# A change to a kernel

A Trainium2 kernel in raw Bass. Each change is traced through the code before it is run; then its result is given, and at the end why.

## The inputs

The reference program's inputs, by name, type and shape:

~~~text
x: float32 [3125, 256]
src: int32 [103125]
dst: int32 [103125]
edge_attr_64: float32 [103125, 64]
edge_type_6: int32 [103125]
edge_weight1: float32 [103125, 1]
node_type_3: int32 [3125]
L0_gnn_Wk: float32 [3, 256, 256]
L0_gnn_bk: float32 [3, 256]
L0_gnn_Wq: float32 [3, 256, 256]
L0_gnn_bq: float32 [3, 256]
L0_gnn_Wv: float32 [3, 256, 256]
L0_gnn_bv: float32 [3, 256]
L0_gnn_Wa: float32 [3, 256, 256]
L0_gnn_ba: float32 [3, 256]
L0_gnn_rel_pri: float32 [6, 4]
L0_gnn_rel_att: float32 [6, 4, 64, 64]
L0_gnn_rel_msg: float32 [6, 4, 64, 64]
L0_gnn_skip: float32 [3]
L0_gnn_ln_g: float32 [3, 256]
L0_gnn_ln_b: float32 [3, 256]
L1_gnn_W_node: float32 [256, 128]
L1_gnn_b_node: float32 [128]
L1_gnn_W_edge: float32 [256, 128]
L1_gnn_b_edge: float32 [128]
L1_gnn_W_mlp: float32 [128, 256]
L1_gnn_b_mlp: float32 [256]
L2_gnn_W1: float32 [320, 256]
L2_gnn_b1: float32 [256]
L2_gnn_W2: float32 [256, 256]
L2_gnn_b2: float32 [256]
L2_gnn_Wg: float32 [320, 256]
L2_gnn_bg: float32 [256]
L2_gnn_gamma: float32 [256]
L2_gnn_beta: float32 [256]
L3_gnn_W1: float32 [256, 256]
L3_gnn_a_src1: float32 [8, 32]
L3_gnn_a_dst1: float32 [8, 32]
L3_gnn_b1: float32 [256]
L3_gnn_W2: float32 [256, 256]
L3_gnn_a_src2: float32 [8, 32]
L3_gnn_a_dst2: float32 [8, 32]
L3_gnn_b2: float32 [256]
~~~

## The kernel

This version passes the check below. Parts that the changes do not touch are left out, as marked.

~~~python
from contextlib import ExitStack
import concourse.bass as bass
from concourse import mybir
F32 = mybir.dt.float32
F32R = mybir.dt.float32r
BF16 = mybir.dt.bfloat16
I32 = mybir.dt.int32
ALU = mybir.AluOpType
ACT = mybir.ActivationFunctionType
AX = mybir.AxisListType
P = 128
D = 256
# ... lines 13 to 15 left out
RELS = 6
# ... lines 17 to 19 left out
U = 3
# ... lines 21 to 33 left out
START = 16
# ... lines 35 to 40 left out
    def turn(self):
        self.eng.sem_clear(self.sem)
        self.n = 0
# ... lines 44 to 49 left out
def gnn(nc, a, out, n_nodes, n_edges):
# ... lines 51 to 56 left out
    GROUPS = NS // U
    TURNS = GROUPS // 2
# ... lines 59 to 114 left out
    iota_row = sb(top, "iota_row", [P, P])
# ... lines 116 to 132 left out
    def prepare():
        with Stage(("consts", "stats_ready", "t_ready", "red_ready", "row_ready", "lo_ready",
# ... lines 135 to 179 left out
            with nc.Block() as block:
# ... lines 181 to 229 left out
                def _(dve):
# ... lines 231 to 240 left out
                    v.tensor_copy(iota_row[:, :], row128_i[:, :])
# ... lines 242 to 416 left out
    def typed_tables():
        with Stage(("masks", "hm", "hT_ps", "hT", "qkv", "kv", "kvT_ps", "kvT", "rel", "rel_a", "rel_v",
                    "weights_ready", "hot", "stored", "link_dve", "zeroed", "b_ready"), ("w_in", "types_in", "b_in", "rel_in", "k_out")) as st:
# ... lines 420 to 425 left out
            DK = D // H0
            rel = st.sb("rel", [P, 2, 2, RELS, DK])
# ... lines 428 to 444 left out
            with nc.Block() as block:
# ... lines 446 to 450 left out
                def _(sp):
# ... lines 452 to 463 left out
                    for h in range(H0):
                        half = slice((h % 2) * 64, (h % 2) * 64 + 64)
                        for n, w in enumerate(("rel_att", "rel_msg")):
                            sp.dma_start(rel[half, n, h // 2, :, :],
# ... lines 468 to 481 left out
                def _(act):
# ... lines 483 to 485 left out
                    def types(b):
                        nc.scalar.copy(hot3[:, :], type_rows[:, ds(b * P, P)]).then_inc(S["hot"], 1)
                    def finish_block(b, ahead):
                        if ahead:
# ... lines 490 to 495 left out
                        for n in range(2):
                            act.wait_ge(S["rel"], START + 4 * b + 2 * n + 1)
# ... lines 498 to 506 left out
                def _(dve):
# ... lines 508 to 525 left out
                    for c in range(2):
                        last = v.tensor_tensor(rel[:, 0, c, :, :], rel[:, 0, c, :, :],
# ... lines 528 to 531 left out
                    link(v.tensor_tensor(mine[:, :, :], type_f[:, :].unsqueeze(2).to_broadcast(wide),
                                         iota_row[:, 0:RELS].unsqueeze(1).to_broadcast(wide), ALU.is_equal))
                    link(v.tensor_scalar(other[:, :, :], mine[:, :, :], -1.0, BIG, ALU.add, ALU.mult))
                    def finish_block(b, ahead):
# ... lines 536 to 538 left out
                        if ahead:
                            mask_turned(b + 1)
                        dve.wait_ge(S["stored"], START + b)
                        for n in range(2):
                            dve.wait_ge(S["rel"], START + 4 * b + 2 * n + 2)
# ... lines 544 to 549 left out
                def _(pe):
# ... lines 551 to 556 left out
                    def finish_block(b, ahead):
                        pe.wait_ge(S["hT"], START + b + 1)
                        pe.wait_ge(S["kvT"], START + b)
                        for lo, hi in ((0, 512), (512, 3 * D)):
# ... lines 561 to 564 left out
                            pe.wait_ge(S["hot"], START + b + 1)
# ... lines 566 to 568 left out
                        if ahead:
# ... lines 570 to 575 left out
                        for n in range(2):
                            for c in range(2):
                                pe.wait_ge(S["rel_v" if c else "rel_a"], START + 2 * b + n)
                                for y in range(2):
                                    half = slice(y * DK, (y + 1) * DK)
                                    last = nc.tensor.matmul(psR[c][:, y * 512:y * 512 + RELS * DK], kvT[half, 2 * n + c, :],
                                                            rel[half, n, c, :, :].rearrange("p r d -> p (r d)"),
                                                            start=True, stop=True)
                                last.then_inc(S["rel"], 1)
# ... lines 585 to 607 left out
    def slot_rows_in(eng, slot, i):
        eng.wait_ge(slot_landed[slot], 16 * SLOTS * (i + 1 + TURNS * group_passes[0]))
# ... lines 610 to 630 left out
    def blocks_of(eng, row, count=1):
        _, values = nc.values_load_multi_w_load_instructions(
            work[0:1, ds(row, count), 2:4], engines=[eng.engine], min_val=0, max_val=NS * NB,
            skip_runtime_bounds_check_because=BOUNDED)
        return [(values[2 * n], values[2 * n + 1]) for n in range(count)]
    def block_number(b):
        return nc.s_assert_within(b, 0, NB - 1, skip_runtime_bounds_check_because=BOUNDED)
    def dst_of(s):
        return dst_rel[:, ds(s * SLOTS + SLOTS, SLOTS)]
    def one_hot(out, rel, columns=None):
        return nc.vector.tensor_tensor(out, rel.unsqueeze(2).to_broadcast([P, SLOTS, P]),
                                       (iota_row[:, :] if columns is None else columns).unsqueeze(1).to_broadcast([P, SLOTS, P]), ALU.is_equal)
    def gather_groups(pool, S, table, idx, rows, stage_idx, freed, lead, read, per_group):
        nc.gpsimd.tensor_copy(stage_idx[:, 0, :], idx[:, 0:U * SLOTS]).then_inc(S["idx_staged"], 1)
        with pool.Fori(0, TURNS) as i:
# ... lines 646 to 666 left out
    def typed_pass():
# ... lines 668 to 670 left out
        WT = 2 * UT * H0
        BACK = WT + T_LANES
        with Stage(("idx_staged", "hotrow", "expanded", "x_hotrow", "x_expanded", "expand_read", "rows_read", "scored",
                    "to_scan_ps", "deltas", "exped", "totalled", "back_ps", "messages", "onehot", "x_onehot", "summed",
# ... lines 675 to 682 left out
            hot = st.sb("hot", [P, UT, SLOTS, P])
            xhot = st.sb("xhot", [P, SLOTS, P])
# ... lines 685 to 697 left out
            rel = st.sb("rel", [P, SLOTS])
# ... lines 699 to 733 left out
            with nc.Block() as block:
                @block.gpsimd
                def _(pool):
# ... lines 737 to 739 left out
                    def group(q, g):
                        pool.wait_ge(S["idx_staged"], START + q + 1)
                        for u in range(UT):
                            slot = UT * g + u
                            pool.wait_ge(S["summed"], START + UT * q + u - 4)
                            hold(pool, held)
                            for j in range(SLOTS):
                                pool.indirect_dma_start(
                                    out=rows[:, slot, j, :], out_offset=None, in_=kv_table,
                                    in_offset=bass.IndirectOffsetOnAxis(ap=stage_idx[:, g, u * SLOTS + j:u * SLOTS + j + 1], axis=0),
                                ).then_inc(typed_landed[slot], 16)
                    PER_TURN = T_SLOTS // UT
                    stage(0, 0)
                    with pool.Fori(0, T_TURNS) as i:
                        for g in range(PER_TURN):
                            q = PER_TURN * i + g
                            group(q, g)
# ... lines 757 to 759 left out
                    group(T_GROUPS, 0)
                @block.sync
                def _(sp):
# ... lines 763 to 803 left out
                    def group(q, first=False):
                        for u in range(UT):
                            s = UT * (q + 1) + u
                            extra_query_rows(s)
                            sp.wait_ge(S["rows_read"], START + s + 1)
                            hold(sp, held)
                            dst_rows(s + UT, u)
                            sp.wait_ge(S["expanded"], START + 2 * s + 2)
                            hold(sp, held)
                            query_rows(s + UT, u)
                            if u == 0:
                                sp.wait_ge(S["totalled"], START + q + 1)
                                hold(sp, held)
                                penalties(q + 1)
                                if not first:
                                    store(q - 1, 1)
                        store(q, 0)
# ... lines 821 to 835 left out
                    group(0, True)
                    with sp.Fori(1, T_GROUPS) as q:
                        group(q)
# ... lines 839 to 853 left out
                def _(dve):
# ... lines 855 to 877 left out
                    def extra_hots(q, u):
# ... lines 879 to 881 left out
                        with dve.If(more):
                            x0, x1 = extras_typed(dve, s + 1)
                            link(v.tensor_scalar(rel[:, :], minus_rel[:, ds(s * SLOTS, SLOTS)], -1.0, None, ALU.mult))
                            with dve.Fori(x0, x1) as x:
# ... lines 886 to 888 left out
                                link(v.tensor_scalar(rel[:, :], rel[:, :], -float(P), None, ALU.add))
                                one_hot(xhot[:, :, :], rel[:, :]).then_inc(S["x_onehot"], 1)
                                dve.wait_ge(S["x_onehot"], START + x + 1)
# ... lines 892 to 911 left out
                    def edge_weights(q):
# ... lines 913 to 924 left out
                        weights = back_view()[:, :, 0:WT]
                        link(v.reciprocal(total[:, :, :], total[:, :, :]))
                        link(v.tensor_tensor(weights, weights, total[:, :, :], ALU.mult))
                    def messages(slot, u):
                        for half in range(2):
                            at = (half * UT + u) * H0
                            values = rows[:, slot, half * HALF:(half + 1) * HALF, D:2 * D].rearrange("p j (h d) -> p j h d", h=H0)
                            last = v.tensor_tensor(values, values, back_view()[:, :, at:at + H0].unsqueeze(3).to_broadcast(
                                [P, HALF, H0, D // H0]), ALU.mult)
                        last.then_inc(S["messages"], 1)
                    def group(q, g, turn, first=False):
                        slot = UT * g
                        ahead_slot = (slot + UT) % T_SLOTS
                        ahead_turn = turn + (slot + UT) // T_SLOTS
                        link.turn()
                        segment_maxima(q)
                        edge_scores(q + 1, 0, ahead_slot, ahead_turn, (0,))
                        if not first:
                            extra_hots(q - 1, 1)
                        segment_totals(q)
                        edge_scores(q + 1, 0, ahead_slot, ahead_turn, (1,))
                        edge_weights(q)
                        messages(slot, 0)
                        extra_hots(q, 0)
                        link(edge_scores(q + 1, 1, ahead_slot + 1, ahead_turn))
                        spread_types(q + 1)
                        messages(slot + 1, 1)
# ... lines 952 to 959 left out
                    group(0, 0, 0, True)
                    with dve.Fori(0, T_TURNS - 1) as i:
                        for g in range(PER_TURN):
                            group(PER_TURN * i + g + 1, (g + 1) % PER_TURN, i + (g + 1) // PER_TURN)
                    for q in range(PER_TURN * (T_TURNS - 1) + 1, T_GROUPS):
                        group(q, q % PER_TURN, q // PER_TURN)
# ... lines 966 to 968 left out
                def _(act):
# ... lines 970 to 981 left out
                    def make_hot(q, u):
# ... lines 983 to 985 left out
                        for j in range(SLOTS):
                            last = nc.scalar.activation(hot[:, u, j, :], iota_row[:, :], ACT.Square,
                                                        bias=minus_rel[:, ds(s * SLOTS + j, 1)])
                        link(last)
                        nc.scalar.activation(hot[:, u, :, :], hot[:, u, :, :], ACT.Relu, bias=ones_col[:, :],
                                             scale=-1.0).then_inc(S["onehot"], 1)
# ... lines 992 to 1027 left out
                    def group(q, first=False):
                        make_extra_hotrows(q + 1, 0)
                        exponentials(q)
                        if not first:
                            take_sums(q - 1, 1)
                        make_extra_hotrows(q + 1, 1)
                        for u in range(UT):
                            make_hot(q, u)
                        for u in range(UT):
                            make_hotrow(q + 2, u, 16 * q + 48)
                        take_sums(q, 0)
# ... lines 1039 to 1043 left out
                    group(0, True)
                    TURN = 1
                    with act.Fori(0, (T_GROUPS - 1) // TURN) as i:
                        for g in range(TURN):
                            group(TURN * i + g + 1)
                    for q in range((T_GROUPS - 1) // TURN * TURN + 1, T_GROUPS):
                        group(q)
                    take_sums(T_GROUPS - 1, 1)
                @block.tensor
                def _(pe):
# ... lines 1054 to 1086 left out
                    def scatter(q, u, slot):
                        s = UT * q + u
                        more = more_of(pe, s + 1)
                        pe.wait_ge(S["messages"], START + s + 1)
                        pe.wait_ge(S["onehot"], START + s + 1)
                        pe.wait_ge(S["opened"], START + s - 1)
                        sum_up(psM[u], hot[:, u, :, :], slot).then_inc(S["summed"], 1)
                        with pe.If(more):
                            x0, x1 = extras_typed(pe, s + 1)
                            pe.wait_ge(S["opened"], START + s + 1)
                            hold(pe, held)
                            with pe.Fori(x0, x1) as x:
                                pe.wait_ge(S["x_onehot"], START + x + 1)
                                pe.wait_ge(S["x_opened"], START + x)
                                sum_up(psM[u], xhot, slot).then_inc(S["x_summed"], 1)
                            pe.wait_ge(S["x_opened"], START + x1)
                            hold(pe, held)
# ... lines 1104 to 1111 left out
                    def turn_back(q):
                        pe.wait_ge(S["totalled"], START + q + 1)
                        pe.wait_ge(S["messages"], START + UT * q)
# ... lines 1115 to 1121 left out
                    def group(q, g, before):
                        turn_scores(q)
                        expand(q + 1, 0)
                        if before is not None:
                            scatter(q - 1, 1, UT * before + 1)
                        turn_back(q)
                        expand(q + 1, 1)
                        scatter(q, 0, UT * g)
# ... lines 1130 to 1133 left out
                    group(0, 0, None)
                    with pe.Fori(0, T_TURNS - 1) as i:
                        for g in range(PER_TURN):
                            group(PER_TURN * i + g + 1, (g + 1) % PER_TURN, g)
                    for q in range(PER_TURN * (T_TURNS - 1) + 1, T_GROUPS):
                        group(q, q % PER_TURN, (q - 1) % PER_TURN)
                    scatter(T_GROUPS - 1, 1, UT * ((T_GROUPS - 1) % PER_TURN) + 1)
    def typed_combine():
        G = H0 * RELS
        with Stage(("flags", "flag_rows", "coefs", "coef_cols", "comb", "hot", "summed", "added", "link_dve", "link_act",
                    "acted"), ("loads", "values", "node_in")) as st:
            S = st.sem
            SIDES = 4
# ... lines 1147 to 1156 left out
            hot = st.sb("hot", [NS, 2, SIDES, P])
# ... lines 1158 to 1160 left out
            with nc.Block() as block:
# ... lines 1162 to 1188 left out
                def _(dve):
# ... lines 1190 to 1238 left out
                    for b in range(NB):
                        if b >= 2:
                            dve.wait_ge(S["summed"], START + b - 1)
                        for side in range(SIDES):
                            last = v.tensor_scalar(hot[:, b % 2, side, :], iota_row[0:NS, :], nodes[:, side, b:b + 1], None, ALU.is_equal)
                        last.then_inc(S["hot"], 1)
# ... lines 1245 to 1252 left out
                def _(pe):
# ... lines 1254 to 1262 left out
                    for b in range(NB):
                        pe.wait_ge(S["hot"], START + b + 1)
                        if b >= 2:
                            pe.wait_ge(S["added"], START + b - 1)
                        for side in range(SIDES):
                            last = nc.tensor.matmul(psM[b % 2][:, 0:SUM_W], hot[:, b % 2, side, :], comb[:, side, :],
# ... lines 1269 to 1273 left out
    def weighted_pass(table):
        with Stage(("idx_staged", "onehot", "x_onehot", "summed", "x_summed", "x_added", "added", "link_dve")) as st:
# ... lines 1276 to 1278 left out
            rel = st.sb("rel", [P, SLOTS])
            hot = st.sb("hot", [P, U, SLOTS, P])
            xhot = st.sb("xhot", [P, SLOTS, P])
            psM = [st.ps(f"psM{n}", [P, 512]) for n in range(2)]
            psZ = st.ps("psZ", [P, 512])
            with nc.Block() as block:
# ... lines 1285 to 1288 left out
                def _(dve):
                    v = nc.vector
                    link = Link(dve, S["link_dve"])
                    def make_hot(s, n):
                        for j in range(SLOTS):
                            last = v.tensor_scalar(hot[:, n, j, :], iota_row[:, :], dst_rel[:, ds(s * SLOTS + SLOTS + j, 1)],
                                                   weight[:, ds(s * SLOTS + j, 1)], ALU.is_equal, ALU.mult)
                        last.then_inc(S["onehot"], 1)
# ... lines 1297 to 1299 left out
                    with dve.Fori(0, TURNS) as i:
                        for n in range(2 * U):
# ... lines 1302 to 1309 left out
                            with dve.If(more):
                                dve.wait_ge(S["added"], START + s + 1)
                                hold(dve, held)
                                link(v.tensor_copy(rel[:, :], dst_of(s)))
                                with dve.Fori(x0, x1) as x:
                                    link.turn()
                                    link(v.tensor_scalar(rel[:, :], rel[:, :], -float(P), None, ALU.add))
                                    for j in range(SLOTS):
                                        last = v.tensor_scalar(xhot[:, j, :], iota_row[:, :], rel[:, j:j + 1],
                                                               weight[:, ds(s * SLOTS + j, 1)], ALU.is_equal, ALU.mult)
                                    last.then_inc(S["x_onehot"], 1)
# ... lines 1321 to 1325 left out
                def _(pe):
# ... lines 1327 to 1330 left out
                    with pe.Fori(0, TURNS) as i:
                        for n in range(2 * U):
                            s = 2 * U * i + n
                            x0, x1, _, more = work_of(pe, s + 1)
                            pe.wait_ge(S["onehot"], START + s + 1)
                            slot_rows_in(pe, n, i)
                            pe.wait_ge(S["added"], START + s - 1)
                            sum_up(psM[n % 2], hot[:, n % U, :, :], n).then_inc(S["summed"], 1)
                            with pe.If(more):
                                with pe.Fori(x0, x1) as x:
                                    pe.wait_ge(S["x_onehot"], START + x + 1)
                                    pe.wait_ge(S["x_added"], START + x)
                                    sum_up(psZ, xhot, n).then_inc(S["x_summed"], 1)
    def edge_mlp_pass():
        with Stage(("onehot", "x_onehot", "pre_ps", "pre", "gate", "rT_ps", "rT", "core", "msg", "summed", "added", "x_summed",
# ... lines 1346 to 1354 left out
            rel = st.sb("rel", [P, SLOTS])
            hot = st.sb("hot", [P, SLOTS, P])
            xhot = st.sb("xhot", [P, SLOTS, P])
# ... lines 1358 to 1371 left out
            with nc.Block() as block:
# ... lines 1373 to 1391 left out
                def _(dve):
                    v = nc.vector
                    link = Link(dve, S["link_dve"])
                    for tile in (table_tile, pre, gate, rT, msg, hot, NODE, psC[0], psC[1]):
# ... lines 1396 to 1400 left out
                    with dve.Fori(0, PAIRS) as i:
                        for u in range(2):
# ... lines 1403 to 1405 left out
                            for k in range(HALF):
# ... lines 1407 to 1424 left out
                                if k == 0:
                                    dve.wait_ge(S["summed"], START + s)
                                    hold(dve, held)
                                    link(v.tensor_copy(rel[:, :], dst_of(s - 1)))
                                    one_hot(hot[:, :, :], rel[:, :]).then_inc(S["onehot"], 1)
                                if k == HALF - 1:
# ... lines 1431 to 1434 left out
                                    with dve.If(more):
                                        with dve.Fori(x0, x1) as x:
                                            link.turn()
                                            link(v.tensor_scalar(rel[:, :], rel[:, :], -float(P), None, ALU.add))
                                            one_hot(xhot[:, :, :], rel[:, :]).then_inc(S["x_onehot"], 1)
# ... lines 1440 to 1473 left out
                def _(pe):
# ... lines 1475 to 1486 left out
                    with pe.Fori(0, PAIRS) as i:
                        for u in range(2):
                            s = 2 * i + u
                            x0, x1, _, more = work_of(pe, s)
                            for k in range(HALF):
# ... lines 1492 to 1518 left out
                                if k == LATE:
                                    pe.wait_ge(S["msg"], START + SLOTS * s + 2 * LATE)
                                    pe.wait_ge(S["onehot"], START + s + 1)
                                    pe.wait_ge(S["added"], START + s)
                                    pe.wait_ge(S["x_added"], START + x0)
                                    sum_up(psM, hot, 1 - u).then_inc(S["summed"], 1)
                                if k == HALF - 1:
                                    with pe.If(more):
                                        with pe.Fori(x0, x1) as x:
                                            pe.wait_ge(S["x_onehot"], START + x + 1)
                                            pe.wait_ge(S["added"], START + s + 1)
                                            pe.wait_ge(S["x_added"], START + x)
                                            sum_up(psM, xhot, 1 - u).then_inc(S["x_summed"], 1)
    def normed(act, out_tile, b, scale=None, bias=None):
        return nc.scalar.activation(out_tile, X[:, block_of(b), :].squeeze(1), ACT.Relu, bias=nmr[:, ds(b, 1)], scale=rstd[:, ds(b, 1)])
    def finish_typed():
        with Stage(("prep", "sk", "tm", "tT_ps", "tT", "trans", "h", "mixed", "var", "std", "norm_ready", "normed",
                    "hot", "affine", "affine_used", "link_dve"), ("w_in",)) as st:
# ... lines 1537 to 1562 left out
            with nc.Block() as block:
# ... lines 1564 to 1574 left out
                def _(act):
# ... lines 1576 to 1578 left out
                    with act.Fori(0, NB) as b:
# ... lines 1580 to 1584 left out
                        nc.scalar.copy(hot3[:, :], type_rows[:, ds(b * P, P)]).then_inc(S["hot"], 1)
# ... lines 1586 to 1591 left out
                    with act.Fori(0, NB) as b:
                        act.wait_ge(S["affine"], START + b)
                        nc.scalar.copy(hot3[:, :], type_rows[:, ds(b * P, P)]).then_inc(S["hot"], 1)
# ... lines 1595 to 1642 left out
                def _(pe):
                    pe.wait_ge(S["w_in"], 16 * 8)
                    with pe.Fori(0, NB) as b:
# ... lines 1646 to 1654 left out
                        pe.wait_ge(S["hot"], START + b + 1)
                        nc.tensor.matmul(psY[:, 0:D], hot3[:, :], ba[:, :], start=False,
                                         stop=True).then_inc(S["trans"], 1)
                    with pe.Fori(0, NB) as b:
                        pe.wait_ge(S["hot"], START + NB + b + 1)
# ... lines 1660 to 1912 left out
    def gat_pass(layer, dst_split):
        with Stage(("idx_staged", "scored", "hotrow", "expanded", "x_hotrow", "x_expanded", "to_scan_ps",
                    "scanned", "back_ps", "diffed", "weights", "messages", "msg_cols", "onehot", "summed", "delta", "factors",
                    "combined", "rows_read", "zeroed", "x_onehot", "x_summed", "x_delta", "x_factors", "x_combined", "link_dve", "link_act"),
# ... lines 1917 to 1921 left out
            dst_row = st.sb("dst_row", [P, U, SUPER], I32)
            hotrow = st.sb("hotrow", [P, U, SLOTS, P], F32R)
            xhotrow = st.sb("xhotrow", [P, SLOTS, P], F32R)
            hot = st.sb("hot", [P, U, SLOTS, P])
            xhot = st.sb("xhot", [P, SLOTS, P])
            msg = st.sb("msg", [P, 2, SLOTS, MSG_W])
            pens = st.sb("pens", [LANES, 2, 2, SUPER], BF16)
            seg = st.sb("seg", [LANES, SUPER])
            et = st.sb("et", [P, SLOTS, U, H3])
            diff = st.sb("diff", [P, 2, SLOTS, U, H3])
            zeros = st.sb("zeros", [P, 2], F32R)
            rel = st.sb("rel", [P, SLOTS])
            absent = st.sb("absent", [P, 1])
            dm = st.sb("dm", [P, H3])
            low = st.sb("low", [P, 2, H3])
            fx = st.sb("fx", [P, 2, H3])
            part = st.sb("part", [P, GAT_W])
            mark = st.sb("mark", [P, 1])
            best = st.sb("best", [P, NB, H3])
            psE = st.ps("psE", [P, 512])
            psX = st.ps("psX", [P, SUPER])
            psU = st.ps("psU", [P, 512])
# ... lines 1944 to 1949 stand in the diff
            def group_view(tile):
                return tile[:, 0:SLOTS * LANES].rearrange("p (j u h) -> p j u h", j=SLOTS, u=U)
            with nc.Block() as block:
                @block.gpsimd
                def _(pool):
                    gather_groups(pool, S, g_table[layer - 1], src_idx, rows, stage_idx, S["messages"], 5, S["scored"], 1)
                @block.sync
                def _(sp):
                    by_super = a["dst_row"].rearrange("(s e) -> s e", e=SUPER)
                    def dst_rows(s, u):
                        sp.dma_start(dst_row[:, u, :], by_super[ds(s, 1), :].squeeze(0).partition_broadcast(P)
                                     ).then_inc(S[f"dst{u}"], 16)
                    def penalties(q, g):
                        for u in range(U):
                            sp.dma_start(pens[u * H3:(u + 1) * H3, g, :, :],
                                         pen_table[ds(U * q + u, 1), 0:2, :].squeeze(0).partition_broadcast(H3)
                                         ).then_inc(S[f"pens{g}"], 16)
                    def group_rows(q):
                        for u in range(U):
                            dst_rows(U * q + u, u)
                    group_rows(0)
                    for g in range(2):
# ... lines 1972 to 1976 left out
                    with sp.Fori(0, TURNS - 1) as i:
                        for g in range(2):
                            q = 2 * i + g
                            sp.wait_ge(S["rows_read"], START + q + 2)
                            group_rows(q + 2)
                            sp.wait_ge(S["scanned"], START + q + 2)
                            penalties(q + 3, 1 - g)
                    for u in range(U):
                        sp.wait_ge(S[f"dst{u}"], 16 * GROUPS)
                    sp.wait_ge(S["pens0"], 16 * U * TURNS + 16 * U)
                    sp.wait_ge(S["pens1"], 16 * U * TURNS)
                @block.vector
                def _(dve):
                    v = nc.vector
                    link = Link(dve, S["link_dve"])
                    def edge_scores(i, g):
                        q = 2 * i + g
                        for u in range(U):
                            slot_rows_in(dve, U * g + u, i)
                        dve.wait_ge(S["expanded"], START + U * q + U)
                        link(v.tensor_tensor(et[:, :, :, :], split_view(0),
                                             rows[:, U * g:U * g + U, :, D:GAT_W].rearrange("p u j h -> p j u h"), ALU.add))
                        link(v.tensor_tensor(et[:, :, :, :], split_view(1), et[:, :, :, :], ALU.add))
# ... lines 2000 to 2006 stand in the diff
                        link(v.tensor_scalar(absent[:, :], sums[:, MSG_W - 1:MSG_W], -RAISE, None, ALU.add))
                        v.scalar_tensor_tensor(dm[:, :], found, absent[:, :], best_b, ALU.add, ALU.subtract).then_inc(count, 1)
                        v.scalar_tensor_tensor(best_b, found, absent[:, :], best_b, ALU.add, ALU.max)
                    def add_scaled(sums, b, count):
                        at = NODE[:, ds(b, 1), :].squeeze(1).rearrange("p (h c) -> p h c", h=H3)
                        wide = [P, H3, HW3]
                        v.tensor_tensor(part[:, :].rearrange("p (h c) -> p h c", h=H3),
                                        sums[:, 0:GAT_W].rearrange("p (h c) -> p h c", h=H3),
                                        fx[:, 1, :].unsqueeze(2).to_broadcast(wide), ALU.mult)
                        link(v.tensor_tensor(at, at, fx[:, 0, :].unsqueeze(2).to_broadcast(wide), ALU.mult))
                        v.tensor_tensor(at, at, part[:, :].rearrange("p (h c) -> p h c", h=H3), ALU.add).then_inc(count, 1)
                    def combine(s, n, ahead, ahead_u, block):
# ... lines 2019 to 2025 stand in the diff
                            raise_max(psZ, b, S["x_delta"])
                            dve.wait_ge(S["x_factors"], START + x + 1)
                            add_scaled(psZ, b, S["x_combined"])
                            dve.wait_ge(S["x_combined"], START + x + 1)
                            hold(dve, held)
                        link.turn()
                        with dve.If(more):
                            link(v.tensor_copy(rel[:, :], dst_of(s)))
                            next_block()
                        link.turn()
                        dve.wait_ge(S["summed"], START + s + 1)
                        raise_max(psM[n], block_number(b0), S["delta"])
                        make_hot(ahead, ahead_u)
                        dve.wait_ge(S["factors"], START + s + 1)
                        add_scaled(psM[n], block_number(b0), S["combined"])
                        with dve.If(more):
                            x0, x1 = extras_of(dve, s + 1)
                            with dve.If(more - 1):
                                with dve.Fori(x0, x1 - 1) as x:
                                    link.turn()
                                    take_extra(x, x0)
# ... lines 2047 to 2050 left out
                    def messages(i, g, u):
                        slot = U * g + u
                        s = 6 * i + slot
                        n = slot % 2
                        dve.wait_ge(S["summed"], START + s - 1)
                        v.tensor_tensor(msg[:, n, :, GAT_W:GAT_W + H3], group_view(psW)[:, :, u, :],
                                        first[:, ds(s * SLOTS, SLOTS)].unsqueeze(2).to_broadcast([P, SLOTS, H3]), ALU.mult)
                        if u == 0:
                            dve.wait_ge(S["weights"], START + 2 * i + g + 1)
                        v.tensor_tensor(
                            msg[:, n, :, 0:GAT_W].rearrange("p j (h c) -> p j h c", h=H3)[:, :, :, 0:HW3 - 1],
                            rows[:, slot, :, 0:D].rearrange("p j (h c) -> p j h c", h=H3),
                            group_view(psU)[:, :, u, :].unsqueeze(3).to_broadcast([P, SLOTS, H3, HW3 - 1]),
                            ALU.mult).then_inc(S["messages"], 1)
                    def segment_maxima(i, g):
                        q = 2 * i + g
                        dve.wait_ge(S[f"pens{g}"], 16 * U * i + 16 * U)
                        dve.wait_ge(S["to_scan_ps"], START + q + 1)
                        hold(dve, held)
                        link(v.tensor_tensor_scan(lanes, pens[:, g, 0, :], lanes, -BIG, ALU.add, ALU.max))
                        v.tensor_tensor_scan(seg[:, ::-1], pens[:, g, 1, ::-1], psX[0:LANES, ::-1], -BIG, ALU.add,
                                             ALU.max).then_inc(S["scanned"], 1)
                    def differences(i, g):
                        q = 2 * i + g
# ... lines 2075 to 2116 stand in the diff
                    def rows_one_hot(out, u, b):
                        flat = out.rearrange("n j p -> n (j p)")
                        link(nc.scalar.activation(flat, dst_row[:, u, :], ACT.Square, bias=minus_node[:, ds(b, 1)]))
                        return nc.scalar.activation(flat, flat, ACT.Relu, bias=ones_col[:, :], scale=-1.0)
                    def make_hotrow(q, u):
                        s = U * q + u
                        (b0, _), = blocks_of(act, s + 1)
                        link.turn()
                        act.wait_ge(S[f"dst{u}"], 16 * q + 16)
                        act.wait_ge(S["expanded"], START + s - 2)
                        hold(act, held)
                        rows_one_hot(hotrow[:, u, :, :], u, block_number(b0)).then_inc(S["hotrow"], 1)
                    def make_extra_hotrows(q):
                        for u in range(U):
                            (b0, more), = blocks_of(act, U * q + u + 1)
                            with act.If(more):
                                x0, x1 = extras_of(act, U * q + u + 1)
                                with act.Fori(x0, x1) as x:
                                    link.turn()
                                    act.wait_ge(S["x_expanded"], START + x)
                                    hold(act, held)
                                    rows_one_hot(xhotrow[:, :, :], u, block_number(b0 + 1 + x - x0)).then_inc(S["x_hotrow"], 1)
                            link.turn()
                        nc.scalar.copy(mark[:, :], ones_col[:, :]).then_inc(S["rows_read"], 1)
                    def factors(delta, turn, count):
                        link.turn()
                        act.wait_ge(delta, turn)
                        nc.scalar.activation(low[:, 0, :], dm[:, :], ACT.Relu)
                        link(nc.scalar.activation(low[:, 1, :], dm[:, :], ACT.Relu, scale=-1.0))
                        nc.scalar.activation(fx[:, :, :], low[:, :, :], ACT.Exp, scale=-1.0).then_inc(count, 1)
                    def make_factors(s):
                        (_, more), = blocks_of(act, s + 1)
                        factors(S["delta"], START + s + 1, S["factors"])
                        with act.If(more):
                            x0, x1 = extras_of(act, s + 1)
                            with act.Fori(x0, x1) as x:
                                factors(S["x_delta"], START + x + 1, S["x_factors"])
                    def message_columns(i, g, u):
                        slot = U * g + u
                        s = 6 * i + slot
                        act.wait_ge(S["combined"], START + s - 1)
                        hold(act, held)
                        nc.scalar.activation(msg[:, slot % 2, :, MSG_W - 1], first[:, ds(s * SLOTS, SLOTS)], ACT.Copy, scale=RAISE)
                        nc.scalar.activation(
                            msg[:, slot % 2, :, 0:GAT_W].rearrange("p j (h c) -> p j h c", h=H3)[:, :, :, HW3 - 1],
                            diff[:, g, :, u, :], ACT.Exp).then_inc(S["msg_cols"], 1)
# ... lines 2163 to 2168 stand in the diff
                        s = 6 * i + U * g
                        message_columns(i, g, 0)
                        message_columns(i, g, 1)
                        make_factors(s)
                        if ahead:
                            make_hotrow(q + 2, 0)
                        message_columns(i, g, 2)
# ... lines 2176 to 2186 stand in the diff
                        for u in range(U):
                            make_hotrow(q, u)
                        make_extra_hotrows(q)
                    weights(0, 0)
                    with act.Fori(0, TURNS - 1) as i:
                        for g in range(2):
                            group(i, g, True)
                    for g in range(2):
                        group(TURNS - 1, g, False, g == 1)
                @block.tensor
                def _(pe):
                    def expand(q, u):
                        s = U * q + u
                        (b0, more), = blocks_of(pe, s + 1)
                        def bring(onehots, b, fresh):
                            for j in range(SLOTS):
                                at = (j * U + u) * 2 * H3
                                last = nc.tensor.matmul(psE[:, at:at + 2 * H3], onehots[:, j, :],
                                                        dst_split[:, ds(b, 1), :, :].rearrange("p b n h -> p (b n h)"), start=(fresh and j == 0),
                                                        stop=True, skip_group_check=True)
                            return last
                        pe.wait_ge(S["hotrow"], START + s + 1)
# ... lines 2209 to 2223 left out
                    def scatter(s, u, n):
                        pe.wait_ge(S["messages"], START + s + 1)
                        pe.wait_ge(S["msg_cols"], START + s + 1)
                        pe.wait_ge(S["onehot"], START + s + 1)
                        pe.wait_ge(S["combined"], START + s - 1)
                        sum_up(psM[n], hot[:, u, :, :], n).then_inc(S["summed"], 1)
                    def scatter_extra(s, n):
                        (_, more), = blocks_of(pe, s + 1)
                        with pe.If(more):
                            x0, x1 = extras_of(pe, s + 1)
                            with pe.Fori(x0, x1) as x:
                                pe.wait_ge(S["x_onehot"], START + x + 1)
                                pe.wait_ge(S["x_combined"], START + x)
                                sum_up(psZ, xhot, n).then_inc(S["x_summed"], 1)
                    def turn_scores(q):
                        pe.wait_ge(S["scored"], START + q + 1)
                        for j in range(SLOTS):
                            last = nc.tensor.transpose(psX[0:LANES, j * P:(j + 1) * P],
                                                       et[:, j, :, :].rearrange("p u h -> p (u h)"), ident[:, :])
                        last.then_inc(S["to_scan_ps"], 1)
                    def turn_back(q):
                        pe.wait_ge(S["scanned"], START + q + 1)
                        hold(pe, held)
                        for j in range(SLOTS):
                            last = nc.tensor.transpose(psW[:, j * LANES:(j + 1) * LANES], seg[:, j * P:(j + 1) * P],
                                                       ident[0:LANES, 0:LANES])
                        last.then_inc(S["back_ps"], 1)
                    def group(i, g, next_scores, next_rows):
# ... lines 2252 to 2265 stand in the diff
                                expand(q + 2, u)
                    pe.wait_ge(S["zeroed"], START + 1)
                    for u in range(U):
                        expand(0, u)
                    turn_scores(0)
                    turn_back(0)
                    for u in range(U):
                        expand(1, u)
                    with pe.Fori(0, TURNS - 1) as i:
                        for g in range(2):
                            group(i, g, True, True)
                    group(TURNS - 1, 0, True, False)
                    group(TURNS - 1, 1, False, False)
    def gat_normalise(layer, last_layer):
        with Stage(("link_dve", "done"), ("w_in", "stored")) as st:
            S = st.sem
            bb = st.sb("bb", [P, D])
            inv = st.sb("inv", [P, NB, H3])
            heads = head_sums()
            by_head = X[:, :, :].rearrange("p b (h c) -> p b h c", h=H3)
            bias = bb[:, :].rearrange("p (h c) -> p h c", h=H3).unsqueeze(1).to_broadcast([P, NB, H3, HW3 - 1])
# ... lines 2287 to 2385 left out
~~~

## The check

Each version is built for the chip and then run in the instruction-level simulator with its race detector on. The run must end, and the outputs must be finite and agree with the reference within bounds. A version can fail by a data race, a semaphore race, a deadlock, NaN or inf, wrong values, a read of memory that it has not written, or a refusal by the build. The simulator fills memory that was never written with NaN and refuses most reads of bytes that still belong to an earlier tile.

## Change 1, to the kernel above

~~~diff
--- before.py
+++ after.py
@@ -1944,6 +1944,7 @@
             psW = st.ps("psW", [P, 512])
             psM = [st.ps(f"psM{n}", [P, 512]) for n in range(2)]
             psZ = st.ps("psZ", [P, 512])
+            columns = psU[:, 512 - P:512]
             lanes = psX[0:LANES, :]
             def split_view(n):
                 return psE[:, 0:SLOTS * U * 2 * H3].rearrange("p (j u n h) -> p j u n h", j=SLOTS, u=U, n=2)[:, :, :, n, :]
@@ -2000,7 +2001,7 @@
                         v.scalar_tensor_tensor(et[:, :, :, :], et[:, :, :, :], 0.2, et[:, :, :, :], ALU.mult,
                                                ALU.max).then_inc(S["scored"], 1)
                     def make_hot(s, u):
-                        one_hot(hot[:, u, :, :], dst_of(s)).then_inc(S["onehot"], 1)
+                        one_hot(hot[:, u, :, :], dst_of(s), columns).then_inc(S["onehot"], 1)
                     def raise_max(sums, b, count):
                         best_b = best[:, ds(b, 1), :].squeeze(1)
                         found = sums[:, GAT_W:GAT_W + H3]
@@ -2019,7 +2020,7 @@
                         b0, more = block
                         def next_block():
                             link(v.tensor_scalar(rel[:, :], rel[:, :], -float(P), None, ALU.add))
-                            one_hot(xhot[:, :, :], rel[:, :]).then_inc(S["x_onehot"], 1)
+                            one_hot(xhot[:, :, :], rel[:, :], columns).then_inc(S["x_onehot"], 1)
                         def take_extra(x, x0):
                             b = block_number(b0 + 1 + x - x0)
                             dve.wait_ge(S["x_summed"], START + x + 1)
@@ -2075,42 +2076,39 @@
                         dve.wait_ge(S["back_ps"], START + q + 1)
                         hold(dve, held)
                         v.tensor_tensor(diff[:, g, :, :, :], et[:, :, :, :], group_view(psW), ALU.subtract).then_inc(S["diffed"], 1)
-                    def first_half(i, g, ahead):
+                    def early_messages(i, g):
+                        messages(i, g, 0)
+                        messages(i, g, 1)
+                    def group(i, g, ahead, blocks):
                         s = 6 * i + U * g
-                        link.turn()
-                        messages(i, g, 0)
-                        blocks = blocks_of(dve, s + 1, U)
                         if ahead:
                             dve.wait_ge(S["diffed"], START + 2 * i + g + 1)
                             edge_scores(i + g, 1 - g)
-                        messages(i, g, 1)
                         combine(s, g % 2, s + U, 0, blocks[0])
                         messages(i, g, 2)
-                        return blocks
-                    def second_half(i, g, ahead, blocks):
-                        s = 6 * i + U * g
                         if ahead:
                             segment_maxima(i + g, 1 - g)
                         combine(s + 1, (g + 1) % 2, s + U + 1, 1, blocks[1])
                         if ahead:
                             differences(i + g, 1 - g)
                         combine(s + 2, g % 2, s + U + 2, 2, blocks[2])
+                        if ahead:
+                            early_messages(i + g, 1 - g)
                     v.memset(NODE[:, :, :], 0.0)
                     v.memset(best[:, :, :], -BIG)
                     v.memset(zeros[:, :].bitcast(F32), 0.0).then_inc(S["zeroed"], 1)
+                    link(v.tensor_copy(columns, iota_row[:, :]))
                     for u in range(U):
                         make_hot(u, u)
                     edge_scores(0, 0)
                     segment_maxima(0, 0)
                     differences(0, 0)
+                    early_messages(0, 0)
                     with dve.Fori(0, TURNS - 1) as i:
                         for g in range(2):
-                            blocks = first_half(i, g, True)
-                            second_half(i, g, True, blocks)
-                    blocks = first_half(TURNS - 1, 0, True)
-                    second_half(TURNS - 1, 0, True, blocks)
-                    blocks = first_half(TURNS - 1, 1, False)
-                    second_half(TURNS - 1, 1, False, blocks)
+                            group(i, g, True, blocks_of(dve, 6 * i + U * g + 1, U))
+                    group(TURNS - 1, 0, True, blocks_of(dve, 6 * TURNS - 5, U))
+                    group(TURNS - 1, 1, False, blocks_of(dve, 6 * TURNS - 2, U))
                 @block.scalar
                 def _(act):
                     link = Link(act, S["link_act"])
@@ -2163,6 +2161,7 @@
                     def weights(i, g):
                         act.wait_ge(S["diffed"], START + 2 * i + g + 1)
                         hold(act, held)
+                        act.wait_ge(S["onehot"], START + 6 * i + U * g + U)
                         nc.scalar.activation(group_view(psU), diff[:, g, :, :, :], ACT.Exp).then_inc(S["weights"], 1)
                     def group(i, g, ahead, last=False):
                         q = 2 * i + g
@@ -2176,11 +2175,11 @@
                         if ahead:
                             make_hotrow(q + 2, 1)
                         make_factors(s + 1)
-                        if not last:
-                            weights(i + g, 1 - g)
                         if ahead:
                             make_hotrow(q + 2, 2)
                         make_factors(s + 2)
+                        if not last:
+                            weights(i + g, 1 - g)
                         if ahead:
                             make_extra_hotrows(q + 2)
                     for q in range(2):
@@ -2252,14 +2251,14 @@
                         q = 2 * i + g
                         s = 6 * i + U * g
                         scatter(s, 0, g % 2)
-                        scatter_extra(s, g % 2)
+                        scatter(s + 1, 1, (g + 1) % 2)
                         if next_scores:
                             turn_scores(q + 1)
-                        scatter(s + 1, 1, (g + 1) % 2)
-                        scatter_extra(s + 1, (g + 1) % 2)
+                        scatter_extra(s, g % 2)
                         scatter(s + 2, 2, g % 2)
                         if next_scores:
                             turn_back(q + 1)
+                        scatter_extra(s + 1, (g + 1) % 2)
                         scatter_extra(s + 2, g % 2)
                         if next_rows:
                             for u in range(U):
~~~

### Trace

1. Hunks in order.
- `columns = psU[:, 512 - P:512]`: a view of psU columns 384 to 511.
- `make_hot` and `next_block`: `one_hot` takes `columns` from PSUM instead of `iota_row`.
- DVE body: `first_half`/`second_half` become `early_messages` plus `group`. One `link.turn()` is removed. `blocks_of` moves to the call.
- DVE prologue: adds `link(v.tensor_copy(columns, ...))` and `early_messages(0, 0)`.
- ACT `weights`: adds a wait on `onehot`. In `group`, `weights` moves behind `make_factors(s + 2)`.
- PE `group`: `scatter(s + 1)` comes before `turn_scores`, and the `scatter_extra` calls come later.

2. Do the new columns overlap the weights in psU? `split_view` needs `SLOTS * U * 2 * H3` <= 512 columns of psE, so `SLOTS * LANES`, with LANES covering U * H3, is at most 256. The weights end below column 384. `columns` is written in the prologue under a `link` before `make_hot(0, 0)`. The bytes are disjoint and initialised.

3. Is the operand legal? `one_hot` is a DVE `tensor_tensor` with `rel` or `dst_rel` in SBUF and `columns` in PSUM. The Trainium skill's PSUM page allows VectorE at most one tensor input from PSUM, and there is exactly one. The output is fp32 in SBUF.

4. Bank conflict: ACT writes psU in `weights` while DVE may read `columns` in the same bank. For group q+1 the new wait is `START + 3(q+1) + 3` = START+3q+6. The prologue gives 3 one-hots and each group 3 more, so after group q the count is 3q+6, reached by `make_hot` in `combine(s + 2)`. With q=0 that is 6: correct.

5. `next_block` can run after that `make_hot` inside the extras loop and its one-hot raises `x_onehot`, not `onehot`. ACT, however, first runs `make_factors(s + 2)`, which waits for every `x_delta` of s+2. The last `x_delta` follows `x_summed`, which follows PE's wait on `x_onehot`. So every read of `columns` is complete before `weights`. On the other side, `early_messages` touches psU only behind `dve.wait_ge(S["weights"], ...)`; its first instruction reads psW. The bank is ordered.

6. PE order, group q, s=3q. `scatter(s+1)` needs messages s+2 (early), msg_cols s+2 (ACT, after combined START+s), onehot s+2 and combined START+s: all available from group q-1. `turn_scores(q+1)` needs scored q+2, produced at the head of the DVE group. `scatter_extra(s)` then serves `combine(s)`. `scatter(s+2)` needs messages s+3 and msg_cols s+3, both after `combine(s)`. `turn_back` needs scanned q+2, which DVE gives before `combine(s+1)`. The extras of s+1 follow. This has no cycle among engines.

7. Buffer reuse. `messages(q+1, 0)` rewrites the msg half of s+1, and `messages(q+1, 1)` the half of s+2. DVE has consumed their extras inside `combine` by then. ACT's `message_columns` for these comes after `make_factors` of the same supers. psW is rewritten by `turn_back(q+1)` only after scanned q+2, behind `messages(i, g, 2)` on DVE. `edge_scores(q+1)` has already waited for the rows of q+1. These hold.

8. The removed `link.turn()`. Printed: `turn` does `self.eng.sem_clear(self.sem)` and `self.n = 0`. So `n` is the build-time count that mirrors the semaphore, and a link waits for that count. The call's own lines are left out, but `n` reset together with the clear has no other printed use. Does the first link of the loop body still match on each trip?

9. Count through the prologue: `columns` copy 1, `edge_scores(0, 0)` two links → 3, `segment_maxima(0, 0)` one → 4. `make_hot`, `differences` and `early_messages` make none and turn nothing. So the loop body is built with n=4.

10. Body, g=0: `blocks_of`, the wait on `diffed`, then `edge_scores(i, 1)`. Its two links are built with targets 5 and 6. None of these contains a turn; the next `link.turn()` is in `combine(s, ...)`, after them.

11. First trip, i=0: the semaphore holds 4, rises to 5 and then 6. Both waits pass. `combine(s)` clears.

12. End of the body, g=1, `combine(s + 2)`: the turn before `dve.wait_ge(S["summed"], ...)` clears to 0; `raise_max` links once and `add_scaled` once → 2. Its last lines are left out. `segment_maxima` links after `combine(s)` with a build-time count although the extras are data dependent, so a closing turn to 0 is likely. Without extras the value is therefore 0 or 2; nothing on the printed lines restores 4. `early_messages` adds no link.

13. Second trip, i=1: the first `tensor_tensor` of `edge_scores(1, 1)` raises the semaphore to 1 (or 3), and DVE waits for 5. Only DVE's own link instructions raise `link_dve`, and the next one stands behind this wait. DVE stops for ever. In the version before, `link.turn()` at the head of `first_half` reset n and the semaphore on every trip, so the waits were 1 and 2.

14. The others follow: `scored` stays at START+3 after the first trip's two groups, so PE's `turn_scores(3)`, waiting for START+4, never passes. For g=1 inside the body the build count follows a turn in `combine`, so only the loop head is wrong. The fault needs at least two trips of `Fori(0, TURNS - 1)`; the value of TURNS is not printed, but a hardware loop with a peeled last turn points to many.

15. Weighing: the riskiest new access, `columns` beside the weights in one bank, is closed by the `onehot` wait and `make_factors(s + 2)`. The lost `link.turn()` does not depend on the schedule and is met on the second loop trip. The forecast is a hang of the vector queue on its own link semaphore. The remaining doubt lies in the unprinted lines of the link call and the end of `combine`.

Verdict before the run: it deadlocks (chance of passing: 8 in 100).

### Result

The version deadlocked.

~~~text
DeadlockException: Deadlock detected!
simulate(): machine quiescent with 26 timeline(s) still parked — deadlock:
  core 0 I-11172: parked on SemWait { wait: SyncWait { sync_type: semaphore, id: 193, ant_name: Some("st17_scored"), wait_mode: sem_ge_reg, wait_value: None, wait_reg: Some("Pool_tmp_11169") }, receive_overhead_ns: 8 }
  core 0 I-11525: parked on SemWait { wait: SyncWait { sync_type: semaphore, id: 219, ant_name: Some("st17_link_dve"), wait_mode: sem_ge_imm, wait_value: Some(5), wait_reg: None }, receive_overhead_ns: 7 }
  core 0 I-13921: parked on SemWait { wait: SyncWait { sync_type: semaphore, id: 179, ant_name: Some("st17_delta"), wait_mode: sem_ge_reg, wait_value: None, wait_reg: Some("Activation_tmp_13918") }, receive_overhead_ns: 8 }
  core 0 I-15483: parked on SemWait { wait: SyncWait { sync_type: semaphore, id: 193, ant_name: Some("st17_scored"), wait_mode: sem_ge_reg, wait_value: None, wait_reg: Some("PE_tmp_15480") }, receive_overhead_ns: 29 }
[cut]
~~~

## Trying a fix

Steps 8 to 13 found it: I-11525 is the vector queue's wait on "st17_link_dve" for 5, the first link of `edge_scores` in the loop body, built after four prologue links. The waits on "st17_scored" and "st17_delta" follow. The repair restores `link.turn()` at the head of `group`.

~~~diff
--- before.py
+++ after.py
@@ -2082,4 +2082,5 @@
                     def group(i, g, ahead, blocks):
                         s = 6 * i + U * g
+                        link.turn()
                         if ahead:
                             dve.wait_ge(S["diffed"], START + 2 * i + g + 1)
~~~

Each group now clears `link_dve` and the build-time count together, so the two links of `edge_scores` wait for 1 and 2 on every trip. The clear stands behind links already awaited, as in `first_half` before. The risk is a fault that the first stop hid: the shared bank of `columns`, the later `scatter_extra` calls or the early messages. Recounted, their waits close; only left-out lines leave doubt. Chance of passing: 85 in 100.

The patched version passed the check.

The run confirms that the turn restored at the head of `group` cures the fault; the patched version was not run on a chip. It gives up no part of the change: the early messages, `columns` and the new PE order stay. That links are awaited before the clear rests on the left-out link call. Only the loop head needed the turn, so `link.turn()` before the `group` call inside `for g in range(2)` is another place.

## Why change 1 failed

The deciding rule comes from the code: a constant wait target inside a hardware loop needs the same starting value on each trip, the one that its build-time count assumes. Here a clear of the semaphore together with that count provides it. Before the change, `link.turn()` in `first_half` gave that, whatever the prologue had counted. A chip would hang too (not run), since only links on that same queue raise this semaphore.

The trace in hindsight. Steps 8 to 13 decided it, and the passing run bears them out. Step 8 inferred the body of the link call from `n`, which the message supports. Step 12 guessed at the unprinted end of `combine` and left 0 or 2; the message prints no semaphore value, but either falls short. That the queue stopped on the second trip is likely; the message prints no trip number. The doubts of steps 4 to 7, the shared psU bank and the new PE order, are not settled by the deadlock itself. The patched version keeps both and passed the simulator, which is not a run on a chip. Step 6 is wrong in one detail: `msg_cols` s+2 is not available from group q-1, since `message_columns(i, g, 1)` stands in ACT's group q. What that call waits for does come from group q-1, so the order still has no cycle there.

To carry over. When a restructuring moves or merges the head of a hardware loop body, check that a semaphore waited on with build-time constants still starts every trip at the value for which the constants were built. A clear with a reset of the count at the head of the body is one way. Compare the count left by the prologue with the one left by the end of the body.
